# A change to a kernel

A Trainium2 kernel in raw Bass. Each change is traced through the code before it is run; then its result is given, and at the end why.

## The inputs

From the reference program:

~~~python
kernel_name = 'mk_gnn_preln_d2_gnn_r32_42bebf'
_drawn_inputs = setup_inputs
def setup_inputs(seed: int=0):
    np.random.seed(seed)
    _w = jnp.asarray
    def _rec_inputs():
        import jax
        import jax.numpy as jnp
        _gk = jax.random.key(seed)
        x = -0.0002117 + 1 * jax.random.normal(jax.random.fold_in(_gk, 1), (3125, 256), jnp.float32)
        src = jax.random.randint(jax.random.fold_in(_gk, 2), (50000,), 0, 3125, jnp.int32)
        dst = jax.random.randint(jax.random.fold_in(_gk, 3), (50000,), 0, 3125, jnp.int32)
        _o = jnp.argsort(dst, stable=True)
        src = src[_o]
        dst = dst[_o]
        edge_type_8 = jax.random.randint(jax.random.fold_in(_gk, 13), (50000,), 0, 8, jnp.int32)
        return (x, src, dst, edge_type_8)
    x, src, dst, edge_type_8 = _rec_inputs()
    def _L0_gnn_setup():
        import jax, jax.numpy as jnp
        import numpy as np
        N = 3125
        E = 50000
        IN = 256
        OUT = 64
        H = 4
        SLOPE = 0.01
        key = jax.random.key(seed)
        k1, k2, k3, k4, k5 = jax.random.split(key, 5)
        h = jax.random.normal(k1, (N, IN), dtype=jnp.float32)
        W = jax.random.normal(k2, (H, OUT, IN), dtype=jnp.float32) * (1.0 / np.sqrt(IN))
        attn = jax.random.normal(k3, (H, 2 * OUT), dtype=jnp.float32) * (1.0 / np.sqrt(2 * OUT))
        edge_src = jax.random.randint(k4, (E,), 0, N, dtype=jnp.int32)
        edge_dst = jax.random.randint(k5, (E,), 0, N, dtype=jnp.int32)
        return {'h': h, 'W': W, 'attn': attn, 'edge_src': edge_src, 'edge_dst': edge_dst}
    _L0_gnn_all = _L0_gnn_setup()
    _L0_gnn_in = {k: v for k, v in _L0_gnn_all.items() if k in ('W', 'attn')}
    del _L0_gnn_all
    def _L1_gnn_setup():
        import jax, jax.numpy as jnp
        import numpy as np
        N_NODES = 50000
        N_EDGES = 25000
        D_IN = 256
        D_OUT = 256
        N_REL = 8
        key = jax.random.key(seed)
        k_x, k_ei, k_et, k_w = jax.random.split(key, 4)
        x = jax.random.normal(k_x, (N_NODES, D_IN), dtype=jnp.float32)
        edge_index = jax.random.randint(k_ei, (2, N_EDGES), 0, N_NODES, dtype=jnp.int32)
        edge_type = jax.random.randint(k_et, (N_EDGES,), 0, N_REL, dtype=jnp.int32)
        limit = float(np.sqrt(6.0 / (D_IN + D_OUT)))
        weight = jax.random.uniform(k_w, (N_REL, D_IN, D_OUT), dtype=jnp.float32, minval=-limit, maxval=limit)
        bias = jnp.zeros((D_OUT,), dtype=jnp.float32)
        return {'x': x, 'edge_index': edge_index, 'edge_type': edge_type, 'weight': weight, 'bias': bias}
    _L1_gnn_all = _L1_gnn_setup()
    _L1_gnn_in = {k: v for k, v in _L1_gnn_all.items() if k in ('weight', 'bias')}
    del _L1_gnn_all
    return {'x': x, 'src': src, 'dst': dst, 'edge_type_8': edge_type_8, 'L0_gnn_W': _L0_gnn_in['W'], 'L0_gnn_attn': _L0_gnn_in['attn'], 'L1_gnn_weight': _L1_gnn_in['weight'], 'L1_gnn_bias': _L1_gnn_in['bias']}
def setup_inputs(seed=0):
    import zlib
    import numpy as np
    out = dict(_drawn_inputs(seed))
    spreads = {'L1_gnn_bias': (0.0, 0.331)}
    factors = {}
    for name, (base, spread) in spreads.items():
        noise = np.random.default_rng([zlib.crc32(name.encode()), seed]).standard_normal(out[name].shape)
        drawn = base * np.exp(spread * noise) if base else spread * noise
        out[name] = jnp.asarray(drawn.astype(out[name].dtype))
    for name, factor in factors.items():
        out[name] = (out[name] * factor).astype(out[name].dtype)
    return out
~~~

## The kernel

This version passes the check below. Parts that the changes do not touch are left out, as marked.

~~~python
import concourse.bass as bass
from concourse import mybir
from contextlib import ExitStack
P = 128
N, E, D = 3125, 50000, 256
H, DH, R = 4, 64, 8
NB = -(-N // P)
NBP = NB + 1
EP, EC = 125, 400
CH, NCH = 100, 4
T = 17
NT = 416
TL = NT - (NB - 1) * T
TG = NT // NCH
ZW = D + 2 * H
ZC = D + 3 * H
MW = D + H
ZR = 4
K = 8
NBATCH = NT // K
RB = 4
XC = 4
FC = 5
# ... lines 24 to 29 stand in the diff
NO_SCORE = -1e30
MAX_SPREAD = 16.0
assert EP * EC == E and CH * NCH == EC and E // P + NB <= NT < E // P + NB + 2 * K and NB % FC == 0 and NB % 2 == 1
assert 0 < TL < T and CB * NB == EC and EC % S == 0 and NBATCH % RB == 0 and RB * K <= 2 * T
def tiles_in(b):
    return T if b < NB - 1 else TL
def pieces(n):
    cuts = [0, (n + 2) // 3, (2 * n + 2) // 3, n]
    return [slice(a, b) for a, b in zip(cuts, cuts[1:])]
# ... lines 39 to 52 left out
def build(nc, x, src, dst, etype, w0, attn, w1, bias, out):
    f32, f16, bf16, i32, u16 = (mybir.dt.float32, mybir.dt.float16, mybir.dt.bfloat16, mybir.dt.int32,
                                mybir.dt.uint16)
    ALU, ACT, AX = mybir.AluOpType, mybir.ActivationFunctionType, mybir.AxisListType
    ds = bass.ds
    with ExitStack() as ctx:
        def sb(name, shape, dt=f32):
            return ctx.enter_context(nc.sbuf_tensor(name, shape, dt))
# ... lines 61 to 67 stand in the diff
        pidx_i = sb("pidx_i", [P, 1], i32)
        iota = sb("iota", [P, P])
        iota16 = sb("iota16", [P, NT], f16)
        pidx = sb("pidx", [P, 1])
        pidx_c = sb("pidx_c", [P, NCH])
        ident = sb("ident", [P, P])
# ... lines 74 to 86 left out
        G = sb("G", [P, 2 * T, ZW])
        G_flat = G[:, :, :].rearrange("p k z -> p (k z)")
        w1s = G_flat[:, T * ZW:T * ZW + 2 * R * D].rearrange("p (j r o) -> p j r o", j=2, r=R)
        stage = G_flat[:, 0:2 * R * D].rearrange("p (s n) -> p s n", s=2)
        xs = sb("xs", [P, NBP, D])
        hn = sb("hn", [P, 2, D])
        hT = sb("hT", [P, 2, 2, P])
        zst = sb("zst", [P, ZR, ZC])
# ... lines 95 to 101 stand in the diff
        half = sb("half", [P, NBP])
        rstd = sb("rstd", [P, NBP])
        nmr = sb("nmr", [P, NBP])
        epst = sb("epst", [P, 1])
        sdm = sb("sdm", [P, NB, 2 * H])
# ... lines 107 to 114 left out
        rden = sb("rden", [P, H])
        w_rows = sb("w_rows", [P, 2, D])
        attn_cols = sb("attn_cols", [P, 2, 2 * H])
        w0T = sb("w0T", [P, 2, ZC])
        bias_b = sb("bias_b", [P, D])
        e_src = sb("e_src", [EP, EC], i32)
        e_dst = sb("e_dst", [EP, EC], i32)
        e_typ = sb("e_typ", [EP, EC], i32)
# ... lines 123 to 126 left out
        ti = sb("ti", [P, NB * T], i32)
# ... lines 128 to 134 left out
        most = sb("most", [NB, 1])
# ... lines 136 to 141 left out
        O = scratch[:, 0:2 * T * P].rearrange("p (k n) -> p k n", n=P)
# ... lines 143 to 160 left out
        lof1 = sb("lof1", [P, NT + 2 * K])
        bt = [sb(f"bt{w}", [P, NT], i32) for w in range(2)]
        rows = sb("rows", [P, 2, T * P], f16)
        OT = sb("OT", [P, 2, T * P], bf16)
        key_rows = OT[0:TG, 0, 0:NCH * P].bitcast(f16).rearrange("p (c e) -> p c e", c=NCH)
        idx_now = sb("idx_now", [P, 1], i32)
        lg = sb("lg", [P, T, 2 * H])
# ... lines 168 to 173 stand in the diff
        s_iota, s_const = sem("iota_made"), sem("consts_made")
        dve_own = sem("dve_own")
        def per_sort(name):
            return [sem(f"{name}{w}") for w in range(2)]
        s_oh, s_cnt, s_cntc, s_tot, s_tiles, s_incl, s_passed, s_bt, s_btc = (
# ... lines 179 to 194 left out
        s_var, s_std, s_ln = sem("var_ready"), sem("std_ready"), sem("ln_ready")
# ... lines 196 to 201 left out
        s_OT, s_sd, s_ev, s_ex, s_msg, s_O, s_agg, s_fin0 = (
            sem(n) for n in ("onehot_turned", "scores_summed", "logits_ready", "weights_ready", "msg_ready", "onehot",
                             "agg_summed", "bucket_final"))
        s_h1, s_hT1, s_hT1c = sem("h1_ready"), sem("h1_turned"), sem("h1_turned_copied")
        s_xt, s_xta, s_xtd = sem("xt_summed"), sem("xt_copied_act"), sem("xt_copied_dve")
        s_xtout = [sem(f"xt_stored{u}") for u in range(2)]
        s_g1 = [sem(f"gathered1_{j}") for j in range(RB * K // 4)]
        s_O1, s_agg1, s_acc1 = sem("onehot1"), sem("agg1_summed"), sem("agg1_taken")
# ... lines 210 to 229 left out
        full = (N // P) * P
        rest = N - full
        @block.sync
        def _(sp):
            def columns(a):
                return a.rearrange("(p t) -> p t", t=EC)
            sp.dma_start(e_dst[:, :], columns(dst)).then_inc(s_dst, 16)
            sp.wait_ge(s_padk, 1)
            for a, (pad, arr) in enumerate(((key_pad, dst), (row_pad, src))):
                sp.dma_start(columns(pad[0:E]), columns(arr)).then_inc(s_key, 16)
                sp.dma_start(pad[E:E + P].rearrange("(a p) -> a p", a=1), pads[:, a, :]).then_inc(s_key, 16)
            for c in range(XC):
                at = slice(c * (NB - 1) // XC, (c + 1) * (NB - 1) // XC)
                sp.dma_start(xs[:, at, :], x[at.start * P:at.stop * P, :].rearrange("(b p) d -> p b d", p=P)).then_inc(s_x[c], 16)
            sp.wait_ge(s_key, 64)
            sp.dma_start(e_nxt[:, :], columns(key_pad[1:E + 1])).then_inc(s_keyn, 16)
            sp.wait_ge(s_xpad, 1)
            sp.dma_start(xs[0:rest, NB - 1, :], x[full:N, :]).then_inc(s_xlast, 16)
            for tile, arr in ((e_src, src), (e_typ, etype)):
                sp.dma_start(tile[:, :], columns(arr)).then_inc(s_edges, 16)
            sp.dma_start(w_rows[:, :, :], w0.rearrange("(j a) o d -> (a o) j d", a=2)).then_inc(s_w0, 16)
            sp.wait_ge(s_azero, 1)
            for j in range(2):
                for a in range(2):
                    for s in range(2):
                        c = s * H + 2 * j + a
                        sp.dma_start(attn_cols[a * DH:(a + 1) * DH, j, c:c + 1],
                                     attn[0:1, s * DH:(s + 1) * DH].rearrange("a d -> d a")).then_inc(s_attn, 16)
            sp.dma_start(bias_b[:, :], bias.rearrange("(a d) -> a d", a=1).to_broadcast((P, D))).then_inc(s_bias, 16)
            for b in range(NB):
                sp.wait_ge(s_zc, b + 1)
                sp.dma_start(z_table[b * P:(b + 1) * P, :], zst[:, b % ZR, 0:ZW]).then_inc(s_zout[b % ZR], 16)
            sp.wait_ge(s_keyrow, 1)
            sp.dma_start(lof_rows.rearrange("(c p e) -> p c e", c=NCH, e=P), key_rows[:, :, :]).then_inc(s_keyout, 16)
            sp.wait_ge(s_keyout, 16)
            for b in range(NB):
                if b >= 2:
                    sp.wait_ge(s_OT, b - 1)
                n = tiles_in(b) * P
                sp.dma_start(rows[:, b % 2, 0:n],
                             lof_rows[b * T * P:b * T * P + n].rearrange("(a e) -> a e", a=1).to_broadcast((P, n))
                             ).then_inc(s_row[b % 2], 16)
# ... lines 272 to 284 stand in the diff
                n = min(FC, NB - 1 - c * FC)
                sp.dma_start(out_v[:, c * FC:c * FC + n, :], xs[:, c * FC:c * FC + n, :]).then_inc(s_out, 16)
            sp.dma_start(out[full:N, :], xs[0:rest, NB - 1, :]).then_inc(s_out, 16)
            sp.wait_ge(s_out, 16 * (NB // FC + 1))
        @block.gpsimd
        def _(pool):
            pool.iota(iota_i[:, :], pattern=[[1, NT]], base=0, channel_multiplier=0).then_inc(s_iota, 1)
            pool.iota(pidx_i[:, :], pattern=[[0, 1]], base=0, channel_multiplier=1).then_inc(s_iota, 1)
            pool.iota(tile_e_i[:, :], pattern=[[TG * P, NCH]], base=0, channel_multiplier=P).then_inc(s_iota, 1)
            pool.iota(ti[:, :], pattern=[[1, NB], [0, T]], base=0, channel_multiplier=0).then_inc(s_iota, 1)
# ... lines 295 to 301 left out
            pool.memset(acc[:, :, :], 0.0).then_inc(s_acc0z, 1)
# ... lines 303 to 307 left out
            with pool.If(pool.value_load(odd_it[0:1, 0:1], min_val=0, max_val=1) > 0):
                for free, copied, landed_in in ((s_mfree, s_midx, s_min), (s_gfree, s_gidx, s_gin)):
                    with pool.Fori(0, NT) as t:
                        pool.wait_ge(free, t + 1)
                        pool.sem_inc(s_turn, 1)
                        pool.tensor_copy(idx_now[:, 0:1], idx1[:, ds(t, 1)]).then_inc(copied, 1)
                        pool.wait_ge(copied, t + 1)
                        pool.sem_inc(s_turn, 1)
                        pool.indirect_dma_start(
                            G[:, 0, :], None, z_table, bass.IndirectOffsetOnAxis(ap=idx_now[:, 0:1], axis=0),
                        ).then_inc(landed_in, 16)
                    pool.wait_ge(free, NT + 1)
                    pool.sem_inc(s_turn, 1)
            pool.wait_ge(s_idx0, 1)
            for b in range(NB):
                if b >= 2:
                    pool.wait_ge(s_agg, b - 1)
                for k in range(tiles_in(b)):
                    q = b * T + k
                    pool.indirect_dma_start(
                        G[:, b % 2 * T + k, :], None, z_table,
# ... lines 329 to 335 stand in the diff
            pool.wait_ge(s_xtout[1], 16 * (NB // 2))
            for t in range(NT):
                if t >= RB * K and t % K == 0:
                    pool.wait_ge(s_agg1, t - (RB - 1) * K)
                pool.indirect_dma_start(
                    G[:, t % (RB * K), 0:D], None, xt_table,
                    bass.IndirectOffsetOnAxis(ap=idx1[:, t:t + 1], axis=0),
                ).then_inc(s_g1[t % (RB * K) // 4], 16)
        @block.vector
        def _(dve):
# ... lines 346 to 349 left out
            V.memset(xs[:, NB - 1:NBP, :], 0.0).then_inc(s_xpad, 1)
# ... lines 351 to 355 left out
            own(V.memset(lof1[:, NT:NT + 2 * K], NO_NODE))
            dve.wait_ge(s_iota, 4)
            V.tensor_copy(iota[:, :], iota_i[:, 0:P])
# ... lines 359 to 364 left out
            V.tensor_scalar(pidx_32[:, :], pidx[:, :], -32.0, None, ALU.add)
            for c in range(NCH):
                own(V.tensor_scalar(pidx_c[:, c:c + 1], pidx[:, :], float(c * CH), None, ALU.add))
            V.tensor_scalar(ident[:, :], iota[:, :], pidx[:, 0:1], None, ALU.is_equal)
            V.tensor_scalar(later, tile_bucket, pidx[0:NB, 0:1], None, ALU.is_gt)
            V.tensor_scalar(most[:, :], pidx[0:NB, :], float(NB - 1), float(-(T - TL) * P), ALU.is_equal, ALU.mult)
            V.memset(cntw[:, :], float(P))
            own(V.memset(base[:, :], 0.0))
            own(V.tensor_scalar(most[:, :], most[:, :], float(T * P), None, ALU.add))
            V.tensor_scalar(part_b[0:32, :], iota[0:32, 0:NB], pidx[0:32, 0:1], None, ALU.is_equal)
            V.tensor_scalar(part_b[32:32 + NB, :], iota[32:32 + NB, 0:NB], pidx_32[32:32 + NB, 0:1], None, ALU.is_equal)
            V.tensor_scalar(before_p[:, :], iota[:, :], pidx[:, 0:1], None, ALU.is_gt)
            V.tensor_scalar(upto_p[:, :], iota[:, :], pidx[:, 0:1], None, ALU.is_ge)
            V.tensor_scalar(before_b[:, :], iota[:, :], pidx[:, 0:1], float(P), ALU.is_gt, ALU.mult)
            for c in range(NCH):
                last = V.tensor_scalar(before_t[:, c, :], iota16[:, 0:EC], pidx_c[:, c:c + 1], None, ALU.is_gt)
            own(last)
            V.sem_inc(s_const, 1)
            def variance(at):
                m_e, m_o = stats[:, at, 1], stats[:, at, 4]
                v_e, v_o = stats[:, at, 2], stats[:, at, 5]
                V.tensor_tensor(mean[:, at], m_e, m_o, ALU.add)
                V.tensor_tensor(half[:, at], m_e, m_o, ALU.subtract)
                own(V.tensor_tensor(var[:, at], v_e, v_o, ALU.add))
                own(V.tensor_tensor(half[:, at], half[:, at], half[:, at], ALU.mult))
                V.tensor_scalar(mean[:, at], mean[:, at], 0.5, None, ALU.mult)
                own(V.tensor_scalar(var[:, at], var[:, at], 1.0 / D, None, ALU.mult))
                V.scalar_tensor_tensor(var[:, at], half[:, at], 0.25, var[:, at], ALU.mult, ALU.add).then_inc(s_var, 1)
            def scale_and_shift(at, call):
                dve.wait_ge(s_std, call)
                own(V.reciprocal(rstd[:, at], rstd[:, at]))
                V.scalar_tensor_tensor(nmr[:, at], mean[:, at], -1.0, rstd[:, at], ALU.mult, ALU.mult).then_inc(s_ln, 1)
            a, b_ = ti[0:EP, 0:EC], tj[0:EP, 0:EC]
            def digits(w, link):
                key = e_dst if w == 0 else e_src
# ... lines 400 to 407 stand in the diff
                link(V.tensor_scalar(b_, key[:, :], P - 1, None, ALU.bitwise_and))
                link(V.tensor_tensor(a, a, b_, ALU.add))
                link(V.tensor_scalar(dig[w][:, 1, :], a, 1.0, None, ALU.add))
            def bucket_onehots(key, link, made):
                link(V.tensor_scalar(b_, key[:, :], 7, None, ALU.logical_shift_right))
                link(V.tensor_copy(hi16[:, :], b_))
                for b in range(NB):
                    last = V.tensor_scalar(onehot_b[0:EP, b, :], hi16[:, :], float(b), None, ALU.is_equal)
                last.then_inc(made, 1)
# ... lines 417 to 420 left out
            def tiles_of_buckets(w, link):
                copy_counts(s_cnt[w], s_cntc[w])
                dve.wait_ge(s_tot[w], 1)
                link(V.tensor_scalar(tiles_i[:, :], bank[7][0:NB, 0:1], float(P - 1), None, ALU.add))
                link(V.tensor_scalar(tiles_i[:, :], tiles_i[:, :], 7, None, ALU.logical_shift_right))
                V.tensor_copy(tiles_f[:, :], tiles_i[:, :]).then_inc(s_tiles[w], 1)
                dve.wait_ge(s_incl[w], 1)
                link(V.tensor_copy(incl[:, :], bank[7][0:NB, 8:9]))
                V.tensor_scalar(passed[:, :], iota16[0:NB, :], incl[:, 0:1], None, ALU.is_ge).then_inc(s_passed[w], 1)
                dve.wait_ge(s_bt[w], 1)
                V.tensor_scalar(bt[w][:, :], bank[6][:, 0:NT], float(NB - 1), None, ALU.min).then_inc(s_btc[w], 1)
            def split_base(w, link):
                dve.wait_ge(s_base[w], 1)
                link(V.tensor_copy(base_i[:, :], bank[7][0:NB, 0:EC]))
                link(V.tensor_scalar(base_i[:, :], base_i[:, :], 5, 5, ALU.logical_shift_right, ALU.logical_shift_left))
                link(V.tensor_copy(base[0:NB, :], base_i[:, :]))
                V.tensor_tensor(base[32:32 + NB, :], bank[7][0:NB, 0:EC], base_i[:, :], ALU.subtract).then_inc(s_based[w], 1)
            def places(w, link):
# ... lines 439 to 445 left out
                link(V.tensor_copy(a, pos[:, :]))
                link(V.tensor_scalar(b_, a, P - 1, None, ALU.bitwise_and))
                V.tensor_copy(plo[w][:, :], b_)
                link(V.tensor_scalar(a, a, 7, None, ALU.logical_shift_right))
                link(V.tensor_scalar(nphi[w][:, :], a, -1.0, 0.5, ALU.mult, ALU.add))
            def place_onehot(w, t, slot, free):
                if free is not None:
                    dve.wait_ge(s_hotu[w], free)
                for g in range(2):
                    V.tensor_scalar(Ls[:, slot, g, :], iota16[0:EP, 0:P], plo[w][:, ds(t, 1)],
                                    dig[w][:, g, ds(t, 1)], ALU.is_equal, ALU.mult).then_inc(s_L[w], 1)
            def sorted_tiles(w, banks, link):
                dve.wait_ge(s_srt[w], 1)
                for g in range(2):
                    link(V.tensor_copy(srt[:, g, :], bank[banks + g][:, 0:NT + 1]))
                for g in range(2):
                    link(V.tensor_tensor(srt[:, g, 0:NT], srt[:, g, 1:NT + 1], srt[:, g, 0:NT], ALU.subtract))
                link(V.tensor_scalar(srt[:, 1, 0:NT], srt[:, 1, 0:NT], 0.5, None, ALU.mult))
                link(V.tensor_scalar(ti[:, 0:NT], srt[:, 1, 0:NT], -1.0, 0.0, ALU.add, ALU.max))
                link(V.tensor_scalar(srt[:, 1, 0:NT], srt[:, 1, 0:NT], 0.0, NO_NODE, ALU.is_equal, ALU.mult))
                link(V.tensor_scalar(tj[:, :], ti[:, 0:NT], P - 1, None, ALU.bitwise_and))
                V.tensor_tensor(lof1[:, 0:NT], srt[:, 1, 0:NT], tj[:, :], ALU.add)
                link(V.tensor_scalar(ti[:, 0:NT], ti[:, 0:NT], 7, None, ALU.logical_shift_right))
                link(V.scalar_tensor_tensor(idx1[:, :], srt[:, 0, 0:NT], 8.0, ti[:, 0:NT], ALU.mult, ALU.add))
            dve.wait_ge(s_dst, 16)
            bucket_onehots(e_dst, own, s_oht)
            for c in range(XC):
                dve.wait_ge(s_x[c], 16)
                for b in range(c * (NB - 1) // XC, (c + 1) * (NB - 1) // XC):
                    V.bn_stats(row(stats, b), row(xs, b))
            dve.wait_ge(s_xlast, 16)
            for b in range(NB - 1, NBP):
                last = V.bn_stats(row(stats, b), row(xs, b))
# ... lines 479 to 484 left out
            V.tensor_reduce(drops[:, :], pos[:, :], AX.X, ALU.add).then_inc(s_drop, 1)
# ... lines 486 to 491 left out
            V.tensor_copy(w0T[:, :, ZW:ZC], a_cols[:, :, H:2 * H]).then_inc(s_wtc, 1)
# ... lines 493 to 500 left out
            V.tensor_scalar(first_i[:, :], first_e[:, :], float(E), None, ALU.min).then_inc(s_firstc, 1)
# ... lines 502 to 507 left out
            V.sem_inc(s_tl, 1)
# ... lines 509 to 520 left out
            V.tensor_scalar(top[:, H:2 * H], top[:, H:2 * H], -1.0, None, ALU.mult).then_inc(s_top, 1)
# ... lines 522 to 527 left out
            V.sem_inc(s_odd, 1)
            def shifts(link):
                link(V.scalar_tensor_tensor(tmp_m[:, :, :], tmp_m[:, :, :], SLOPE, tmp_m[:, :, :], ALU.mult, ALU.max))
                V.tensor_tensor(sdm[:, :, 0:H], sd, tmp_m[:, :, :], ALU.subtract)
                link(V.scalar_tensor_tensor(sdm[:, :, H:2 * H], sd, SLOPE, tmp_m[:, :, :], ALU.mult, ALU.subtract))
            own(V.tensor_tensor(tmp_m[:, :, :], sd,
                                top_all[:, 0:H].rearrange("p (a h) -> p a h", a=1).to_broadcast((P, NB, H)), ALU.add))
# ... lines 535 to 538 left out
            with dve.If(dve.value_load(odd_it[0:1, 0:1], min_val=0, max_val=1) > 0):
                slow = Chain(dve, slow_own)
                digits(0, slow)
                bucket_onehots(e_dst, slow, s_oh[0])
# ... lines 543 to 545 left out
                V.sem_inc(s_sorting, 1)
# ... lines 547 to 552 left out
                V.sem_inc(s_mfree, 1)
                with dve.Fori(0, NT) as t:
                    slow.enter(t, 4)
                    b = V.value_load(bt[0][0:1, ds(t, 1)], min_val=0, max_val=NB - 1)
                    V.tensor_scalar(O[:, 0, :], iota[:, :], lof1[:, ds(t, 1)], None, ALU.is_equal)
                    dve.wait_ge(s_min, t * 16 + 16)
                    for h in range(H):
                        last = V.tensor_scalar(O[:, 1 + h, :], ident[:, :], G[:, 0, D + h:D + h + 1], None, ALU.mult)
                    last.then_inc(s_mdiag, 1)
                    dve.wait_ge(s_mspread, t + 1)
                    slow(V.tensor_scalar(O[:, 5, :], bank[2][:, 0:P], -1.0, -NO_SCORE, ALU.add, ALU.mult))
                    slow(V.tensor_tensor(O[:, 6:6 + H, :], bank[3][:, :].rearrange("p (h e) -> p h e", h=H),
                                         O[:, 5:6, :].to_broadcast((P, H, P)), ALU.add))
                    slow(V.tensor_reduce(ev[:, 0, :], O[:, 6:6 + H, :], AX.X, ALU.max))
                    slow(V.tensor_tensor(row(tmp_m, b), row(tmp_m, b), ev[:, 0, :], ALU.max))
                    V.sem_inc(s_mfree, 1)
                    slow.leave(4, NT)
                slow(V.tensor_tensor(tmp_m[:, :, :], tmp_m[:, :, :], sd, ALU.add))
                shifts(slow)
                V.sem_inc(s_gfree, 1)
                with dve.Fori(0, NT) as t:
# ... lines 574 to 576 left out
                    V.tensor_scalar(O[:, 0, :], iota[:, :], lof1[:, ds(t, 1)], None, ALU.is_equal).then_inc(s_gO, 1)
                    dve.wait_ge(s_gT, t + 1)
                    V.tensor_copy(O[:, 1, :], bank[2][:, 0:P]).then_inc(s_gTc, 1)
                    dve.wait_ge(s_gsd, t + 1)
                    dve.wait_ge(s_gin, t * 16 + 16)
                    slow(V.tensor_tensor(lg[:, 0, :], G[:, 0, D:ZW], bank[3][:, 0:2 * H], ALU.add))
                    slow(V.scalar_tensor_tensor(ev[:, 0, :], lg[:, 0, 0:H], 0.0, lg[:, 0, H:2 * H], ALU.min, ALU.max))
                    slow(V.tensor_scalar(ev[:, 0, :], ev[:, 0, :], 0.0, None, ALU.min))
                    V.sem_inc(s_gev, 1)
                    dve.wait_ge(s_gex, t + 1)
                    slow(V.tensor_tensor(G[:, 0, 0:D].rearrange("p (h d) -> p h d", h=H),
                                         G[:, 0, 0:D].rearrange("p (h d) -> p h d", h=H),
                                         G[:, 0, D:MW].rearrange("p (h a) -> p h a", a=1).to_broadcast((P, H, DH)), ALU.mult))
                    V.sem_inc(s_gmsg, 1)
                    dve.wait_ge(s_gagg, t + 1)
                    slow(V.tensor_tensor(row(acc, b), row(acc, b), bank[4][:, 0:MW], ALU.add))
                    V.sem_inc(s_gfree, 1)
                    slow.leave(5, NT)
                slow(V.memset(lof0[:, :], NO_NODE))
            own(V.tensor_copy(sd3[:, :, 0, :], sdm[:, :, :]))
            own(V.tensor_tensor(sd_left[:, :, :], sdm[:, :, :], sd3[:, :, 0, :], ALU.subtract))
# ... lines 598 to 605 stand in the diff
                if b >= 2:
                    dve.wait_ge(s_agg, b - 1)
                n, at = tiles_in(b), b % 2 * T
                onehots(lof0, b * T, O[:, at:at + n, :], n).then_inc(s_O, 1)
            def bucket_turned(b):
# ... lines 611 to 613 left out
                n = tiles_in(b) * P
                V.tensor_scalar(OT[:, b % 2, 0:n], rows[:, b % 2, 0:n], pidx[:, 0:1], None, ALU.is_equal).then_inc(s_OT, 1)
            def logits(b):
                n, at = tiles_in(b), b % 2 * T
                g = G[:, at:at + n, :]
# ... lines 619 to 636 stand in the diff
                    place_onehot(1, c, c % S, c - S + 1 if c >= S else None)
            def finish_bucket(b):
# ... lines 639 to 651 stand in the diff
            bucket_onehot(0)
            for b in range(NB):
                c = b * CB
                logits(b)
                columns(c, c + 4)
# ... lines 657 to 660 left out
                    bucket_onehot(b + 1)
                columns(c + 4, c + CB)
                last = finish_bucket(b)
            own(last)
            variance(slice(0, NB))
# ... lines 666 to 672 stand in the diff
                    copy_hT(b + 1)
                if b >= 2:
# ... lines 675 to 685 stand in the diff
            def load_buckets(name, t0):
                regs = [dve.alloc_register(f"bucket_{name}_{k}") for k in range(K)]
                dve.load(regs, bt[1][0:1, ds(t0, K)])
                return [dve.snap(r, donate=True, min_val=0, max_val=NB - 1) for r in regs]
            with dve.Fori(0, NBATCH // RB) as i:
                for s in range(RB):
                    t0 = i * RB * K + s * K
                    at = (s + 2) % RB * K
                    onehots(lof1, t0 + 2 * K, O[:, at:at + K, :], K).then_inc(s_O1, 1)
                    buckets_of = load_buckets(f"dve1{s}", t0)
# ... lines 696 to 705 stand in the diff
                V.scalar_tensor_tensor(q, r, 0.0, q, ALU.max, ALU.add).then_inc(s_fin, 1)
        @block.scalar
        def _(act):
            A = nc.scalar
            def deviation(at, call):
                act.wait_ge(s_var, call)
                A.activation(rstd[:, at], var[:, at], ACT.Sqrt, bias=epst[:, 0:1]).then_inc(s_std, 1)
            def tile_step(w, t, slot, free):
                if free is not None:
                    act.wait_ge(s_hotu[w], free)
                A.activation(Hs[:, slot, 0:NT + 1], step16[0:EP, :], ACT.Sign, bias=nphi[w][:, ds(t, 1)]).then_inc(s_H[w], 1)
            act.wait_ge(s_const, 1)
            deviation(slice(0, NBP), 1)
            act.wait_ge(s_ln, 1)
            def make_h(b):
                if b >= 2:
                    act.wait_ge(s_hT, b - 1)
                A.activation(hn[:, b % 2, :], xs[:, b, :], ACT.Relu, bias=nmr[:, b:b + 1], scale=rstd[:, b:b + 1]).then_inc(s_h, 1)
            def copy_hT(b):
# ... lines 725 to 727 left out
                A.copy(hT[:, b % 2, :, :].rearrange("p j n -> p (j n)"), bank[b % 2][:, 0:D]).then_inc(s_hTc, 1)
            def copy_z(b):
# ... lines 730 to 733 left out
                A.copy(zst[:, b % ZR, :], bank[2 + b % 2][:, 0:ZC]).then_inc(s_zc, 1)
                act.wait_ge(s_zc, b + 1)
                A.copy(sall[:, b, :], zst[:, b % ZR, D:ZC]).then_inc(s_zs, 1)
# ... lines 737 to 746 left out
            with act.If(act.value_load(odd_it[0:1, 0:1], min_val=0, max_val=1) > 0):
                act.wait_ge(s_sorting, 1)
                with act.Fori(0, EC // S) as i:
                    for k in range(S):
                        tile_step(0, i * S + k, k, i * S + (k + 1))
                with act.Fori(0, NT) as t:
                    act.wait_ge(s_gev, t + 1)
                    A.activation(G[:, 0, D:MW], ev[:, 0, :], ACT.Exp).then_inc(s_gex, 1)
# ... lines 755 to 760 stand in the diff
            deviation(slice(0, NB), 2)
            act.wait_ge(s_ln, 2)
            def next_h(b):
                if b >= 2:
                    act.wait_ge(s_hT1, b - 1)
                A.activation(hn[:, b % 2, :], xs[:, b, :], ACT.Relu, bias=nmr[:, b:b + 1], scale=rstd[:, b:b + 1]).then_inc(s_h1, 1)
            next_h(0)
            next_h(1)
            for b in range(NB):
                if b + 2 < NB:
                    next_h(b + 2)
                if b >= 2:
# ... lines 773 to 779 stand in the diff
            T_.sem_inc(s_hotu[0], S)
            def edges_of_buckets(made, summed):
                pe.wait_ge(made, 1)
                for c in range(NCH):
                    for b in range(NB):
                        last = T_.matmul(bank[6][0:CH, c * NB + b:c * NB + b + 1], onehot_b[0:EP, b, c * CH:(c + 1) * CH],
                                         ones16[0:EP, 0:1], start=True, stop=True)
                last.then_inc(summed, 1)
            def totals(copied, summed):
                pe.wait_ge(copied, 1)
                for c in range(NCH):
                    last = T_.matmul(bank[7][0:NB, 0:1], cntT[0:CH, c, :], ones16[0:CH, 0:1], start=(c == 0), stop=(c == NCH - 1))
                last.then_inc(summed, 1)
# ... lines 793 to 796 left out
            for k in range(2):
                for j in range(2):
                    T_.transpose(bank[4][:, (k * 2 + j) * P:(k * 2 + j + 1) * P], w_rows[:, j, k * P:(k + 1) * P], ident[:, :])
            for k in range(2):
                for j in range(2):
                    last = T_.matmul(bank[5][:, k * 2 * H:(k + 1) * 2 * H], w_rows[:, j, k * P:(k + 1) * P],
                                     attn_cols[:, j, :], start=(j == 0), stop=(j == 1))
            last.then_inc(s_wt, 1)
            def turn_h(b):
# ... lines 806 to 808 left out
                for j in range(2):
                    last = T_.transpose(bank[b % 2][:, j * P:(j + 1) * P], hn[:, b % 2, j * P:(j + 1) * P], ident[:, :])
                last.then_inc(s_hT, 1)
            def layer0_table(b):
# ... lines 813 to 815 left out
                for j in range(2):
                    last = T_.matmul(bank[2 + b % 2][:, 0:ZC], hT[:, b % 2, j, :], w0T[:, j, :], start=(j == 0), stop=(j == 1))
                last.then_inc(s_z, 1)
            def tiles_of_buckets(w):
                totals(s_cntc[w], s_tot[w])
                pe.wait_ge(s_tiles[w], 1)
                T_.matmul(bank[7][0:NB, 8:9], upto_p[0:NB, 0:NB], tiles_f[:, :], start=True, stop=True).then_inc(s_incl[w], 1)
                pe.wait_ge(s_passed[w], 1)
                T_.matmul(bank[6][:, 0:NT], ones16[0:NB, :], passed[:, :], start=True, stop=True).then_inc(s_bt[w], 1)
            def columns_before(w):
                T_.matmul(bank[7][0:NB, 0:EC], before_b[0:NB, 0:NB], tiles_f[:, 0:1].to_broadcast((NB, EC)), start=True, stop=False)
                for c in range(NCH):
                    last = T_.matmul(bank[7][0:NB, 0:EC], cntT[0:CH, c, :], before_t[0:CH, c, :], start=False, stop=(c == NCH - 1))
                last.then_inc(s_base[w], 1)
            def places(w):
                pe.wait_ge(s_based[w], 1)
                for b in range(NB):
# ... lines 833 to 835 left out
                    T_.matmul(o, before_p[0:EP, 0:EP], onehot_b[0:EP, b, :], start=True, stop=False)
                    T_.matmul(o, part_b[:, b:b + 1].to_broadcast((32 + NB, EP)), base[:, :], start=False,
                              stop=True).then_inc(s_rank[w], 1)
            def open_sums(banks):
                for g in range(2):
                    T_.matmul(bank[banks + g][:, 0:NT + 1], zeros16[0:EP, 0:P], zeros16[0:EP, :], start=True, stop=False)
            def sort_column(w, banks, t, slot):
                pe.wait_ge(s_L[w], t * 2 + 2)
                pe.wait_ge(s_H[w], t + 1)
                for g in range(2):
                    last = T_.matmul(bank[banks + g][:, 0:NT + 1], Ls[:, slot, g, :], Hs[:, slot, 0:NT + 1], start=False, stop=False)
                last.then_inc(s_hotu[w], 1)
            def close_sums(banks, w):
                for g in range(2):
                    last = T_.matmul(bank[banks + g][:, 0:NT + 1], zeros16[0:EP, 0:P], zeros16[0:EP, :], start=False, stop=True)
                last.then_inc(s_srt[w], 1)
# ... lines 852 to 855 left out
            for c in range(NCH):
                last = T_.matmul(bank[4][0:TG, 2 * c:2 * c + 2], later[:, c * TG:(c + 1) * TG], cntw[:, :], start=True, stop=True)
            last.then_inc(s_first, 1)
            T_.matmul(bank[5][:, 0:1], ones_f[0:EP, :], drops[:, :], start=True, stop=False)
            T_.matmul(bank[5][:, 0:1], ones_f[0:NB, :], over[:, :], start=False, stop=True).then_inc(s_odds, 1)
# ... lines 861 to 868 left out
            for c in range(NCH):
                T_.transpose(bank[4][:, c * TG:(c + 1) * TG], keyF[:, c, :], ident[0:TG, 0:TG])
                last = T_.transpose(bank[5][:, c * TG:(c + 1) * TG], rowF[:, c, :], ident[0:TG, 0:TG])
            last.then_inc(s_tt, 1)
# ... lines 873 to 880 left out
            with pe.If(pe.value_load(odd_it[0:1, 0:1], min_val=0, max_val=1) > 0):
# ... lines 882 to 891 left out
                with pe.Fori(0, NT) as t:
                    pe.wait_ge(s_mdiag, t + 1)
                    T_.transpose(bank[2][:, 0:P], O[:, 0, :], ident[:, :])
                    T_.matmul(bank[3][:, :], ones_f[:, :], O[:, 1:1 + H, :].rearrange("p h e -> p (h e)"),
                              start=True, stop=True).then_inc(s_mspread, 1)
                with pe.Fori(0, NT) as t:
                    pe.wait_ge(s_gO, t + 1)
                    T_.transpose(bank[2][:, 0:P], O[:, 0, :], ident[:, :]).then_inc(s_gT, 1)
                    pe.wait_ge(s_gTc, t + 1)
                    T_.matmul(bank[3][:, 0:2 * H], O[:, 1, :], sd_now[:, :], start=True, stop=True).then_inc(s_gsd, 1)
                    pe.wait_ge(s_gmsg, t + 1)
                    T_.matmul(bank[4][:, 0:MW], O[:, 0, :], G[:, 0, 0:MW], start=True, stop=True).then_inc(s_gagg, 1)
            def scores(b):
# ... lines 905 to 907 left out
                for k in range(tiles_in(b)):
                    last = T_.matmul(bank[2 + b % 2][:, k * 6 * H:(k + 1) * 6 * H], OT[:, b % 2, k * P:(k + 1) * P],
                                     sd3[:, b, :, :].rearrange("p s c -> p (s c)"), start=True, stop=True)
                last.then_inc(s_sd, 1)
# ... lines 912 to 917 stand in the diff
                    pe.wait_ge(s_msg, 3 * b + m + 1)
                    for k in range(ks.start, ks.stop):
                        last = T_.matmul(bank[b % 2][:, 0:MW], O[:, at + k, :], G[:, at + k, 0:MW], start=(k == 0), stop=(k == n - 1))
                last.then_inc(s_agg, 1)
# ... lines 922 to 929 left out
                    sort_column(1, 6, t, t % S)
                aggregate(b)
                for t in range(c + 4, c + CB):
                    sort_column(1, 6, t, t % S)
# ... lines 934 to 943 stand in the diff
                for c in range(4):
                    if b >= 1:
# ... lines 946 to 952 stand in the diff
            pe.wait_ge(s_w1, 32)
            for b in range(NB):
                if b + 1 < NB:
                    turn_h1(b + 1)
                layer1_table(b)
            pe.wait_ge(s_sorted1, 1)
            pe.wait_ge(s_xta, 2 * NB)
            pe.wait_ge(s_xtd, 2 * NB)
            with pe.Fori(0, NBATCH // RB) as i:
                for s in range(RB):
                    t0 = i * RB * K + s * K
                    pe.wait_ge(s_O1, i * RB + (s + 1))
                    for k in range(K):
# ... lines 966 to 972 stand in the diff
    import numpy as _np
    import concourse.bacc as _bacc
    from concourse import mybir as _mybir
    from concourse.bass_utils import run_bass_kernel_spmd as _run
    nc = _bacc.Bacc("TRN2", target_bir_lowering=False, num_devices=1)
    arrays, args = {}, []
    for name in _INS:
        a = _np.ascontiguousarray(inputs[name])
        arrays[f"in_{name}_dram"] = a
        args.append(nc.dram_tensor(f"in_{name}_dram", a.shape, _mybir.dt.from_np(a.dtype), kind="ExternalInput").ap())
    for i, (shape, dtype) in enumerate(_OUTS):
        dt = _mybir.dt.from_np(_np.dtype(dtype))
        args.append(nc.dram_tensor(f"out_{i}_dram", shape, dt, kind="ExternalOutput").ap())
# ... lines 986 to 988 left out
~~~

## The check

Each version is built for the chip and then run in the instruction-level simulator with its race detector on. The run must end, and the outputs must be finite and agree with the reference within bounds. A version can fail by a data race, a semaphore race, a deadlock, NaN or inf, wrong values, a read of memory that it has not written, or a refusal by the build. The simulator fills memory that was never written with NaN and refuses most reads of bytes that still belong to an earlier tile.

## Change 1, to the kernel above

~~~diff
--- before.py
+++ after.py
@@ -24,6 +24,8 @@
 S = 10
 CB = EC // NB
 RANK_BANKS = (4, 5, 2, 3)
+XB = (2, 3, 5, 1)
+AB = 4
 EPS = 1e-5
 SLOPE = 0.01
 NO_NODE = -200.0
@@ -61,7 +63,7 @@
         def sem(name):
             return ctx.enter_context(nc.semaphore(name))
         z_table = nc.dram_tensor("z_table", (NB * P, ZW), f32, kind="Internal").ap()
-        xt_table = nc.dram_tensor("xt_table", (R * N, D), f32, kind="Internal").ap()
+        xt_table = nc.dram_tensor("xt_table", (NB * P * R, D), f32, kind="Internal").ap()
         key_pad = nc.dram_tensor("key_pad", (E + P,), i32, kind="Internal").ap()
         row_pad = nc.dram_tensor("row_pad", (E + P,), i32, kind="Internal").ap()
         lof_rows = nc.dram_tensor("lof_rows", (NT * P,), f16, kind="Internal").ap()
@@ -95,7 +97,6 @@
         sall = sb("sall", [P, NB, 3 * H])
         acc = sb("acc", [P, NB, MW])
         acc1 = acc[:, :, 0:D]
-        num = sb("num", [P, MW])
         stats = sb("stats", [P, NBP, 6])
         mean = sb("mean", [P, NBP])
         var = sb("var", [P, NBP])
@@ -168,6 +169,8 @@
         ev = sb("ev", [P, T, H])
         sd_now = sb("sd_now", [P, 2 * H])
         bank = [ctx.enter_context(nc.psum_tensor(f"bank{i}", [P, 512], f32)) for i in range(8)]
+        iota_ps = bank[4][:, 0:P]
+        weights = bank[5][:, 0:T * H].rearrange("p (k h) -> p k h", h=H)
         s_xlast, s_xpad, s_dst, s_edges, s_w0, s_attn, s_azero, s_w1, s_bias = (
             sem(n) for n in ("x_last_in", "x_pad", "targets_in", "edges_in", "w0_in", "attn_in", "attn_zeroed", "w1_in", "bias_in"))
         s_x = [sem(f"x_in{c}") for c in range(XC)]
@@ -272,13 +275,11 @@
             sp.wait_ge(s_agg, NB - 1)
             for j in range(2):
                 sp.dma_start(w1s[:, j, :, :], w1[:, j * P:(j + 1) * P, :].rearrange("r p o -> p r o")).then_inc(s_w1, 16)
-            xt_v = xt_table.rearrange("(r n) d -> n r d", n=N)
-            for b in range(NB):
-                n = P if b < NB - 1 else rest
+            xt_v = xt_table.rearrange("(n r) d -> n (r d)", r=R)
+            for b in range(NB):
                 sp.wait_ge(s_xta, 2 * b + 2)
                 sp.wait_ge(s_xtd, 2 * b + 2)
-                sp.dma_start(xt_v[b * P:b * P + n, :, :],
-                             stage[0:n, b % 2, :].rearrange("p (r d) -> p r d", r=R)).then_inc(s_xtout[b % 2], 16)
+                sp.dma_start(xt_v[b * P:(b + 1) * P, :], stage[:, b % 2, :]).then_inc(s_xtout[b % 2], 16)
             out_v = out[0:full, :].rearrange("(b p) d -> p b d", p=P)
             for c in range(NB // FC):
                 sp.wait_ge(s_fin, c + 1)
@@ -329,7 +330,7 @@
                         bass.IndirectOffsetOnAxis(ap=idx0[:, q:q + 1], axis=0),
                     ).then_inc(s_g[b % 2], 16)
             pool.wait_ge(s_bias, 16)
-            pool.wait_ge(s_fin0, NB)
+            pool.wait_ge(s_ln, 2)
             pool.tensor_copy(acc1, bias_b[:, :].rearrange("p (a d) -> p a d", a=1).to_broadcast((P, NB, D))).then_inc(s_acc1z, 1)
             pool.wait_ge(s_sorted1, 1)
             pool.wait_ge(s_xtout[0], 16 * (NB // 2 + 1))
@@ -400,8 +401,8 @@
                 if w == 0:
                     link(V.tensor_copy(a, e_src[:, :]))
                 else:
-                    link(V.tensor_scalar(a, e_typ[:, :], float(N), None, ALU.mult))
-                    link(V.tensor_tensor(a, a, e_dst[:, :], ALU.add))
+                    link(V.tensor_scalar(a, e_dst[:, :], 3, None, ALU.logical_shift_left))
+                    link(V.tensor_tensor(a, a, e_typ[:, :], ALU.add))
                 link(V.tensor_scalar(b_, a, 4, None, ALU.logical_shift_right))
                 V.tensor_copy(dig[w][:, 0, :], b_)
                 link(V.tensor_scalar(a, a, 15, 7, ALU.bitwise_and, ALU.logical_shift_left))
@@ -598,8 +599,9 @@
             own(V.tensor_copy(sd3[:, :, 1, :], sd_left[:, :, :]))
             own(V.tensor_tensor(sd3[:, :, 2, :], sd_left[:, :, :], sd3[:, :, 1, :], ALU.subtract))
             V.sem_inc(s_sdm, 1)
+            own(V.tensor_copy(iota_ps, iota[:, :]))
             def onehots(lof, t0, into, n):
-                return V.tensor_tensor(into, iota[:, :].rearrange("p (a n) -> p a n", a=1).to_broadcast((P, n, P)),
+                return V.tensor_tensor(into, iota_ps.rearrange("p (a n) -> p a n", a=1).to_broadcast((P, n, P)),
                                        lof[:, ds(t0, n)].rearrange("p (k a) -> p k a", a=1).to_broadcast((P, n, P)),
                                        ALU.is_equal)
             def bucket_onehot(b):
@@ -619,18 +621,19 @@
                 sums = bank[2 + b % 2][:, 0:n * 6 * H].rearrange("p (k s c) -> p k s c", s=3, c=2 * H)
                 dve.wait_ge(s_sd, b + 1)
                 dve.wait_ge(s_g[b % 2], landed(b))
-                own(V.tensor_tensor(lg[:, 0:n, :], g[:, :, D:ZW], sums[:, :, 0, :], ALU.add))
+                total = sums[:, :, 0, :]
+                own(V.tensor_tensor(total, g[:, :, D:ZW], total, ALU.add))
                 for s in range(1, 3):
-                    own(V.tensor_tensor(lg[:, 0:n, :], lg[:, 0:n, :], sums[:, :, s, :], ALU.add))
-                own(V.scalar_tensor_tensor(ev[:, 0:n, :], lg[:, 0:n, 0:H], 0.0, lg[:, 0:n, H:2 * H], ALU.min, ALU.max))
+                    own(V.tensor_tensor(total, total, sums[:, :, s, :], ALU.add))
+                own(V.scalar_tensor_tensor(ev[:, 0:n, :], total[:, :, 0:H], 0.0, total[:, :, H:2 * H], ALU.min, ALU.max))
                 V.tensor_scalar(ev[:, 0:n, :], ev[:, 0:n, :], 0.0, None, ALU.min).then_inc(s_ev, 1)
             def messages(b):
-                dve.wait_ge(s_ex, b + 1)
+                dve.wait_ge(s_ex, 2 * b + 1)
                 for ks in pieces(tiles_in(b)):
                     n = ks.stop - ks.start
                     g = G[:, b % 2 * T + ks.start:b % 2 * T + ks.stop, :]
                     z = g[:, :, 0:D].rearrange("p k (h d) -> p k h d", h=H)
-                    V.tensor_tensor(z, z, g[:, :, D:MW].rearrange("p k (h a) -> p k h a", a=1).to_broadcast((P, n, H, DH)),
+                    V.tensor_tensor(z, z, weights[:, ks, :].rearrange("p k (h a) -> p k h a", a=1).to_broadcast((P, n, H, DH)),
                                     ALU.mult).then_inc(s_msg, 1)
             def columns(c0, c1):
                 for c in range(c0, c1):
@@ -639,13 +642,15 @@
                 dve.wait_ge(s_agg, b + 1)
                 if b == 0:
                     dve.wait_ge(s_acc0z, 1)
-                own(V.tensor_tensor(num[:, :], bank[b % 2][:, 0:MW], acc[:, b, :], ALU.add))
-                V.sem_inc(s_fin0, 1)
+                num = bank[b % 2][:, 0:MW]
+                own(V.tensor_tensor(num, num, acc[:, b, :], ALU.add))
                 own(V.tensor_scalar(rden[:, :], num[:, D:MW], 1e-9, None, ALU.max))
                 own(V.reciprocal(rden[:, :], rden[:, :]))
-                q = num[:, 0:D].rearrange("p (h d) -> p h d", h=H)
-                own(V.tensor_tensor(q, q, rden[:, :].rearrange("p (h a) -> p h a", a=1).to_broadcast((P, H, DH)), ALU.mult))
-                own(V.tensor_tensor(xs[:, b, :], xs[:, b, :], num[:, 0:D], ALU.add))
+                for h in range(H):
+                    at = slice(h * DH, (h + 1) * DH)
+                    last = V.scalar_tensor_tensor(xs[:, b, at], num[:, at], rden[:, h:h + 1], xs[:, b, at], ALU.mult, ALU.add)
+                own(last)
+                V.sem_inc(s_fin0, 1)
                 return V.bn_stats(stats[:, b, :], xs[:, b, :])
             bucket_turned(0)
             bucket_turned(1)
@@ -666,7 +671,7 @@
             scale_and_shift(slice(0, NB), 2)
             def copy_hT(b):
                 dve.wait_ge(s_hT1, b + 1)
-                V.tensor_copy(hT[:, b % 2, :, :].rearrange("p j n -> p (j n)"), bank[b % 2][:, 0:D]).then_inc(s_hT1c, 1)
+                V.tensor_copy(hT[:, b % 2, :, :].rearrange("p j n -> p (j n)"), bank[0][:, b % 2 * D:(b % 2 + 1) * D]).then_inc(s_hT1c, 1)
             copy_hT(0)
             for b in range(NB):
                 if b + 1 < NB:
@@ -675,11 +680,11 @@
                     dve.wait_ge(s_xtout[b % 2], 16 * (b // 2))
                 for c in range(2, 4):
                     dve.wait_ge(s_xt, b * 4 + c + 1)
-                    V.tensor_copy(stage[:, b % 2, c * 512:(c + 1) * 512], bank[2 + c][:, :]).then_inc(s_xtd, 1)
+                    V.tensor_copy(stage[:, b % 2, c * 512:(c + 1) * 512], bank[XB[c]][:, :]).then_inc(s_xtd, 1)
                 if b == 0:
                     sorted_tiles(1, 6, own)
                     V.sem_inc(s_sorted1, 1)
-            V.sem_inc(s_acc1, K)
+            V.sem_inc(s_acc1, AB)
             dve.wait_ge(s_acc1z, 1)
             for n in range(2):
                 onehots(lof1, n * K, O[:, n * K:(n + 1) * K, :], K).then_inc(s_O1, 1)
@@ -696,10 +701,10 @@
                     for k in range(K):
                         b = buckets_of[k]
                         dve.wait_ge(s_agg1, t0 + (k + 1))
-                        dve.wait_ge(s_acc1, t0 + (k + K))
+                        dve.wait_ge(s_acc1, t0 + (k + AB))
                         r = acc1[:, ds(b, 1), :].rearrange("p b d -> p (b d)")
-                        V.tensor_tensor(r, r, bank[k][:, 0:D], ALU.add).then_inc(s_acc1, 1)
-            dve.wait_ge(s_acc1, NT + K)
+                        V.tensor_tensor(r, r, bank[k % AB][:, 0:D], ALU.add).then_inc(s_acc1, 1)
+            dve.wait_ge(s_acc1, NT + AB)
             with dve.Fori(0, NB // FC) as c:
                 r = acc1[:, ds(c * FC, FC), :]
                 q = xs[:, ds(c * FC, FC), :]
@@ -755,6 +760,7 @@
             for b in range(NB):
                 n, at = tiles_in(b), b % 2 * T
                 act.wait_ge(s_ev, b + 1)
+                A.activation(weights[:, 0:n, :], ev[:, 0:n, :], ACT.Exp).then_inc(s_ex, 1)
                 A.activation(G[:, at:at + n, D:MW], ev[:, 0:n, :], ACT.Exp).then_inc(s_ex, 1)
                 for c in range(b * CB, (b + 1) * CB):
                     tile_step(1, c, c % S, c - S + 1 if c >= S else None)
@@ -773,7 +779,7 @@
                     act.wait_ge(s_xtout[b % 2], 16 * (b // 2))
                 for c in range(2):
                     act.wait_ge(s_xt, b * 4 + c + 1)
-                    A.copy(stage[:, b % 2, c * 512:(c + 1) * 512], bank[2 + c][:, :]).then_inc(s_xta, 1)
+                    A.copy(stage[:, b % 2, c * 512:(c + 1) * 512], bank[XB[c]][:, :]).then_inc(s_xta, 1)
         @block.tensor
         def _(pe):
             T_ = nc.tensor
@@ -912,6 +918,7 @@
             def aggregate(b):
                 n, at = tiles_in(b), b % 2 * T
                 pe.wait_ge(s_O, b + 1)
+                pe.wait_ge(s_ex, 2 * b + 2)
                 if b >= 2:
                     pe.wait_ge(s_fin0, b - 1)
                 for m, ks in enumerate(pieces(n)):
@@ -934,10 +941,10 @@
             close_sums(6, 1)
             def turn_h1(b):
                 pe.wait_ge(s_h1, b + 1)
-                if b >= 2:
-                    pe.wait_ge(s_hT1c, b - 1)
+                if b >= 1:
+                    pe.wait_ge(s_hT1c, b)
                 for j in range(2):
-                    last = T_.transpose(bank[b % 2][:, j * P:(j + 1) * P], hn[:, b % 2, j * P:(j + 1) * P], ident[:, :])
+                    last = T_.transpose(bank[0][:, b % 2 * D + j * P:b % 2 * D + (j + 1) * P], hn[:, b % 2, j * P:(j + 1) * P], ident[:, :])
                 last.then_inc(s_hT1, 1)
             def layer1_table(b):
                 pe.wait_ge(s_hT1c, b + 1)
@@ -946,7 +953,7 @@
                         pe.wait_ge(s_xta if c < 2 else s_xtd, (b - 1) * 2 + c % 2 + 1)
                     for q in range(2):
                         for j in range(2):
-                            last = T_.matmul(bank[2 + c][:, q * D:(q + 1) * D], hT[:, b % 2, j, :], w1s[:, j, 2 * c + q, :],
+                            last = T_.matmul(bank[XB[c]][:, q * D:(q + 1) * D], hT[:, b % 2, j, :], w1s[:, j, 2 * c + q, :],
                                              start=(j == 0), stop=(j == 1))
                     last.then_inc(s_xt, 1)
             turn_h1(0)
@@ -966,7 +973,7 @@
                         if k % 4 == 0:
                             pe.wait_ge(s_g1[(s * K + k) // 4], i * 64 + 64)
                         pe.wait_ge(s_acc1, t0 + (k + 1))
-                        T_.matmul(bank[k][:, 0:D], O[:, s * K + k, :], G[:, s * K + k, 0:D], start=True, stop=True).then_inc(s_agg1, 1)
+                        T_.matmul(bank[k % AB][:, 0:D], O[:, s * K + k, :], G[:, s * K + k, 0:D], start=True, stop=True).then_inc(s_agg1, 1)
 _INS = ['x', 'src', 'dst', 'edge_type_8', 'L0_gnn_W', 'L0_gnn_attn', 'L1_gnn_weight', 'L1_gnn_bias']
 _OUTS = [((N, D), 'float32')]
 def kernel(**inputs):
~~~

### Trace

1. Hunks in order.
 - Constants `XB = (2, 3, 5, 1)` and `AB = 4`.
 - `xt_table` becomes 25·128·8 = 25600 rows.
 - SBUF `num` is dropped.
 - `iota_ps` is bank 4, columns 0:128; `weights` is bank 5, columns 0:68.
 - The sync store writes row n·8+r from all 128 partitions.
 - Pool waits `s_ln` ≥ 2 instead of `s_fin0` ≥ NB.
 - `digits(1)` uses `dst*8 + type`.
 - `onehots` reads `iota_ps`.
 - `logits` accumulates in bank 2 or 3 instead of `lg`.
 - `messages` waits 2b+1 and reads `weights`.
 - `finish_bucket` works in bank b%2, and `s_fin0` moves later.
 - The `h1` transposes use the two halves of bank 0; the layer-1 table uses the XB banks.
 - Layer-1 aggregation uses banks 0..3 with `s_acc1` based at 4.
 - ACT makes two Exp calls per bucket; PE gains `pe.wait_ge(s_ex, 2 * b + 2)`.

2. Table rows. The largest index is 3124·8+7 = 24999, below 25600. Its high digit is 24999 >> 4 = 1562, exact in fp16. The view "(n r) d -> n (r d)" puts relation r at columns r·256, and `layer1_table` puts relation 2c+q at c·512+q·256. These agree. The last block writes rows 24576..25599, in bounds. Its pad rows come from `V.memset(xs[:, NB - 1:NBP, :], 0.0)` and then layer 0, and padding edges point at row 0 because of the `max` with 0.0 on `ti`.

3. Is `acc` overwritten too early now that Pool waits on `s_ln`? The second `s_ln` increment comes from `scale_and_shift(slice(0, NB), 2)`, which follows `finish_bucket(24)`, `own(last)` and `variance`. Every read of `acc[:, b, :]` has completed by then, and that chain needs nothing Pool issues afterwards.

4. Bank 4. The DVE copy into `iota_ps` stands after the If block, whose last bank-4 read is in `row(acc, b) + bank[4]`. `plo[1]` and `dig[1]` are needed by `columns` inside the bucket loop, and no printed line between the copy and that loop makes them, so the rank-bank work comes earlier. Later printed PE writes use banks 0..3, 5, 6 and 7. `onehots` then has one PSUM input (`iota_ps`) and one SBUF input (`lof`), which is legal.

5. Bank 5 and `s_ex`. For bucket 0, ACT's first Exp brings `s_ex` to 1 and the second to 2. `messages(0)` waits 1 and reads `weights`. For bucket 1 the values are 3 and 4, for bucket 24 they are 49 and 50. The Trainium skill gives ScalarE a strict FIFO queue, so the first value stands for the first call. ACT rewrites `weights` for b+1 only after `s_ev` ≥ b+2, and DVE posts that after `messages(b)` and after `finish_bucket(b)`, which waits for the aggregation that consumed every message.

6. Can the second Exp still be reading `ev` when `logits(b+1)` overwrites it, since `messages` waits only 2b+1? PE waits `s_ex` ≥ 2b+2 before aggregating, and DVE waits `s_agg` ≥ b+1 in `finish_bucket(b)` before `logits(b+1)`. That closes it. The second Exp writes G columns 256:260 while DVE multiplies columns 0:256; the bytes are disjoint.

7. `logits`, first instruction: `V.tensor_tensor(total, g[:, :, D:ZW], total, ALU.add)`. For n = 17, `total` is a strided fp32 view of bank 2 or 3, where 17·24 = 408 columns fit in 512. One input is SBUF G, the other PSUM, and the fp32 output to PSUM is legal.

8. `logits`, second instruction: `V.tensor_tensor(total, total, sums[:, :, s, :], ALU.add)` for s = 1, 2. Here `total` is `sums[:, :, 0, :]` and the other input is the same bank: both tensor inputs are in PSUM. The old line had `lg` in SBUF as its first input. The next line, `V.scalar_tensor_tensor(ev, total[:, :, 0:H], 0.0, total[:, :, H:2 * H], ALU.min, ALU.max)`, also takes two PSUM tensors. The Trainium skill's PSUM page says a VectorE instruction may take at most one tensor input from PSUM, and that a second one is read as zeros with no error reported. Pointer scalars are exempt, but neither operand here is one.

9. Following that rule, the s = 1, 2 additions add nothing, so the rounding remainders of `sdm` are lost. Then `ev` = max(min(total_lo, 0), 0) = 0, and the following min with 0 keeps 0. Every weight becomes exp(0) = 1, so the attention becomes a plain mean over edges. The values stay finite, and the error reaches every node's layer-0 result on every schedule. Nothing printed restores the scores.

10. `finish_bucket`: `num + acc` has one PSUM input. `scalar_tensor_tensor(xs, num[:, at], rden[:, h:h+1], xs, mult, add)` has PSUM `num`, an SBUF pointer scalar and SBUF `xs`; one PSUM tensor, legal. `s_fin0` is posted after `own(last)`, so `aggregate(b+2)` rewrites the bank only after its last read.

11. Bank 0 transposes. `turn_h1(1)` waits `s_hT1c` ≥ 1, so DVE has finished reading the other half of the bank. Middle trip: `turn_h1(12)` waits 12, which `copy_hT(11)` supplies; DVE reaches that copy before it needs `s_hT1` ≥ 13. Last: `turn_h1(24)` waits 24. No cycle forms. `layer1_table(0)` writes banks 2, 3, 5 and 1 after `copy_hT(0)`, which follows all layer-0 DVE reads.

12. Layer-1 ring. `s_acc1` starts at 4. PE at t = 0..3 waits 1..4, already met. At t = 4 it waits 5, meaning add 0 has drained bank 0. DVE at t waits t+4, its own previous increments. At t = 415 PE waits 416, and the final wait is 420 = NT+AB. K = 8 is a multiple of 4, so k % 4 equals t % 4. The earlier `s_xta` and `s_xtd` waits of 50 free banks 1, 2 and 3.

13. Weighing. The orderings in steps 3, 5, 6 and 10 to 12 close by printed waits. What stands out is step 8: instructions on every bucket take two PSUM tensors, which the stated hardware rule does not support. By that rule the run ends with finite but wrong attention weights. A refusal of the operand pair by the build is the neighbouring possibility, and a simulator that does not model the limit would let the version through. The forecast is wrong values.

Verdict before the run: it gives wrong values (chance of passing: 33 in 100).

### Result

The version was refused by the build.

~~~text
AssertionError: tensor_tensor: in0 and in1 cannot both be in PSUM; an instruction reads at most one non-scalar input from PSUM (copy one to SBUF first)
  line 993, in kernel: build(nc, *args)
  line 345, in build: @block.vector
  line 660, in _: logits(b)
  line 627, in logits: own(V.tensor_tensor(total, total, sums[:, :, s, :], ALU.add))
~~~

## Trying a fix

Step 8 found it: the refused line 627 is its `tensor_tensor(total, total, sums[:, :, s, :])`, with in0 and in1 both in PSUM. The build stops before the `scalar_tensor_tensor` that step 8 also names, two PSUM halves of `total`. Accumulating in SBUF `lg` mends both.

~~~diff
--- before.py
+++ after.py
@@ -622,6 +622,6 @@
                 dve.wait_ge(s_sd, b + 1)
                 dve.wait_ge(s_g[b % 2], landed(b))
-                total = sums[:, :, 0, :]
-                own(V.tensor_tensor(total, g[:, :, D:ZW], total, ALU.add))
+                total = lg[:, 0:n, :]
+                own(V.tensor_tensor(total, g[:, :, D:ZW], sums[:, :, 0, :], ALU.add))
                 for s in range(1, 3):
                     own(V.tensor_tensor(total, total, sums[:, :, s, :], ALU.add))
~~~

With `total` in `lg`, each addition reads at most one PSUM tensor and the final `scalar_tensor_tensor` reads none. `lg` is still allocated with room for T tiles, and `own` orders its reuse. The other printed PSUM readers, `onehots`, `messages` and `finish_bucket`, pair PSUM with SBUF only. The refusal hid everything after it, so a later build refusal or a race at left-out lines remains possible, though the printed waits close. Chance of passing: 86 in 100.

The patched version passed the check.

The run confirms that the patched version, which was not run on a chip, builds and agrees with the reference. The patch cures the fault for the check: the operand pairs are changed, and no assertion is loosened. It gives up the part of the change that kept the score sums in PSUM. The rest of the change stays, and no other printed instruction pairs two PSUM tensors. The try's list of printed PSUM readers was short: `split_base` and the layer-1 addition `V.tensor_tensor(r, r, bank[k % AB][:, 0:D], ALU.add)` read PSUM too, each with one PSUM tensor input. That `own` orders the reuse of `lg` rests on left-out lines. The one run tested all hunks together, so none is proven alone.

## Why change 1 failed

The Trainium skill's PSUM page allows a VectorE instruction at most one tensor input from PSUM and exempts pointer scalars; the builder asserts this limit on operands. `bank` comes from `nc.psum_tensor`, so any view of it counts as PSUM, whichever columns it names. Before the change, `lg` in SBUF held the running sum: each addition read one PSUM view, and the `scalar_tensor_tensor` read none.

On a chip. The build refuses this version, so no program exists and nothing reaches a chip.

The trace in hindsight. Step 8 found the exact instruction, including that "The old line had `lg` in SBUF as its first input". Steps 9 and 13 went wrong on the outcome. Step 9 took the skill page's zeros with no error reported as the result, and step 13 ranked "wrong values" above "A refusal of the operand pair by the build". The assumption left untested was that the builder admits the pair. That page sentence describes execution and does not rule out a check of operands at build time, so it does not contradict the message.

The printed code gives the memory of both operands. A limit on operand memories, broken by statically known tensors, can be tested when the instruction is built, before any value exists. Step 9's arithmetic about lost remainders and weights of 1 was therefore not run. Step 8's other suspect, the `scalar_tensor_tensor`, breaks the same rule, and the patched version moves it to `lg` too; its own refusal was never seen. The passing run showed no second fault.

To carry over. When a change moves a VectorE operand from SBUF into PSUM, list the memory of both tensor inputs of every instruction that reads it. Two PSUM tensor inputs in a `tensor_tensor` are refused at build time, so the silent result that a page gives for execution is not the first failure.
